# A change to a kernel

A Trainium2 kernel in raw Bass. Each change is traced through the code before it is run; then its result is given, and at the end why.

## The inputs

From the reference program:

~~~python
kernel_name = 'mk_decoder_postln_d1_seqx_r8_675d49'
~~~

The reference program's inputs, by name, type and shape:

~~~text
x: float32 [4, 256, 256]
itok_BxS_13_99985: int32 [4, 256]
ctx_2048: float32 [4, 256, 256]
L0_attn_q_proj: float32 [256, 256]
L0_attn_k_proj: float32 [256, 256]
L0_attn_v_proj: float32 [256, 256]
L0_attn_o_proj: float32 [256, 256]
L0_ffn_Wr: float32 [256, 4]
L0_ffn_br: float32 [4]
L0_ffn_Wg: float32 [4, 256, 1024]
L0_ffn_Wu: float32 [4, 256, 1024]
L0_ffn_Wd: float32 [4, 1024, 256]
~~~

## The kernel

This version passes the check below. Parts that the changes do not touch are left out, as marked.

~~~python
from contextlib import ExitStack
import numpy as np
import concourse.bass as bass
import concourse.mybir as mybir
F32, F16, BF16, I32 = mybir.dt.float32, mybir.dt.float16, mybir.dt.bfloat16, mybir.dt.int32
ALU, ACT, AX = mybir.AluOpType, mybir.ActivationFunctionType, mybir.AxisListType
P = 128
B, S, D = 4, 256, 256
H, DK = 16, 16
E, F = 4, 1024
T = B * S
NT = T // P
TB = S // P
# ... lines 14 to 16 left out
G = 4
NG = H // G
PAIRS = H // 2
STEPS = B * NG
AHEAD = NG + 1
SLOT = 64
ROW = D + 2
VOCAB_PART = 12500 // E
W_SCALE = 256.0
# ... lines 26 to 29 left out
PARTS = ((0, 7), (7, NS))
PART_BANK = (6, 1)
# ... lines 32 to 35 left out
CH = 1024
NCTX = E * NK * D // CH
# ... lines 38 to 44 left out
def build(nc, x_tok, xT, ids, wqkvT, woT, ctxT, Wr, br, Wf, out):
    ctx = ExitStack()
    with ctx:
        def sb(name, shape, dt):
            return ctx.enter_context(nc.sbuf_tensor(name, shape, dt))
        def sem(name):
            return ctx.enter_context(nc.semaphore(name))
# ... lines 52 to 59 left out
        identH = sb("identH", [P, P], F16)
        identB = sb("identB", [P, P], BF16)
        before = sb("before", [P, P], F16)
# ... lines 63 to 73 left out
        ids_sb = sb("ids_sb", [P, NT], I32)
        ge = sb("ge", [P, E + 1, NT], F32)
        oh = sb("oh", [P, NS, E], F16)
        cnt = sb("cnt", [P, E, NS], F32)
        run = sb("run", [P, E, NS], F32)
        over = sb("over", [P, E, NT], F32)
# ... lines 80 to 107 left out
        def carve(shape, dt):
            n = int(np.prod(shape))
            size = n * (4 if dt in (F32, I32) else 2)
            a = arena[:, at[0] // 4:(at[0] + size) // 4]
            at[0] += size
            assert at[0] <= ARENA, at[0]
            if dt != F32:
                a = a.bitcast(dt)
            names = "abcd"[:len(shape)]
            return a.rearrange(f"p ({' '.join(names)}) -> p {' '.join(names)}", **dict(zip(names, shape)))
        wqkv_hi = carve([NK, 3 * D], F16)
        wqkv_lo = carve([NK, 3 * D], F16)
        wo_hi = carve([NK, D], F16)
        wo_lo = carve([NK, D], F16)
        QT = [carve([H, S], F16) for _ in range(2)]
        KT = [carve([PAIRS, S], F16) for _ in range(2)]
        tail = E * EW - (H + PAIRS) * S
        QT.append(wf_hi[:, tail:tail + H * S].rearrange("p (h t) -> p h t", h=H))
        KT.append(wf_hi[:, tail + H * S:].rearrange("p (h t) -> p h t", h=PAIRS))
        Qs = [carve([H, 4, DK], F16) for _ in range(2)]
        Ks = [carve([H, 4, DK], F16) for _ in range(2)]
        Vs = carve([NT, H, 2 * DK + 2], F16)
        Pf = carve([3, G * P], F32)
        Ph = [carve([3, G * P], F16) for _ in range(2)]
# ... lines 132 to 142 stand in the diff
        X2 = carve([NS, ROW], F32)
        a_hi = [carve([NK, P], F16) for _ in range(2)]
        a_lo = [carve([NK, P], F16) for _ in range(2)]
        sg = carve([F], F32)
        hh = carve([F], F32)
        h_hi = carve([NF, P], F16)
        h_lo = carve([NF, P], F16)
        x2T = carve([NK, P], F32)
        xrow = carve([D], F32)
        res = [carve([D], F32) for _ in range(2)]
        fin = [carve([D], F32) for _ in range(2)]
        late = [carve([CH], F32) for _ in range(LATE)]
        ps = ctx.enter_context(nc.psum_tensor("ps", [P, 8, 512], F32))
        def ps16(k, rows=slice(0, P)):
            return ps[rows, k, :].bitcast(F16)
        sorted2 = nc.dram_tensor("sorted2", [NS * P, ROW], F32, kind="Internal").ap()
        sorted3 = nc.dram_tensor("sorted3", [NR3, ROW], F32, kind="Internal").ap()
        in_ids, in_wo, in_xtok, in_r = (sem(n) for n in ("in_ids", "in_wo", "in_xtok", "in_r"))
        in_wqkv = [sem(f"in_wqkv{k}") for k in range(NK)]
        in_xT = [sem(f"in_xT{b}") for b in range(B)]
        in_ch = [sem(f"in_ch{r}") for r in range(RING)]
        in_late = [sem(f"in_late{r}") for r in range(LATE)]
        const_z, const_r, const_s, const_m, const_q2, fillrow = (sem(n) for n in (
            "const_z", "const_r", "const_s", "const_m", "const_q2", "fillrow"))
        filled = sem("filled")
# ... lines 168 to 175 stand in the diff
            "oT_rdy", "oT_hi", "oT_lo", "wo_rdy", "res1", "bn1", "mv1", "rs1", "x1_rdy"))
        link_v, link_g = sem("link_v"), sem("link_g")
        oh_rdy, cnt_rdy, cnt_sb, pos_rdy, tile_rdy = (sem(n) for n in ("oh_rdy", "cnt_rdy", "cnt_sb", "pos_rdy", "tile_rdy"))
        scat2, scat3 = sem("scat2"), sem("scat3")
        scat_out = [sem(f"scat_out{i}") for i in range(2)]
        ld2 = [sem(f"ld2_{i}") for i in range(NS)]
        ld3 = [sem(f"ld3_{i}") for i in range(PEEL + 2)]
        a2T, a2hi, a2lo, z_rdy, sg2, h2, h2T, h2hi, h2lo, y2, r2, bn2, mv2, rs2, x2_rdy, x2T_rdy, x2T_sb, lg_rdy = (
            sem(n) for n in ("a2T", "a2hi", "a2lo", "z_rdy", "sg2", "h2", "h2T", "h2hi", "h2lo", "y2", "r2", "bn2", "mv2",
                             "rs2", "x2_rdy", "x2T_rdy", "x2T_sb", "lg_rdy"))
        lg_sb, ex_rdy, w_rdy, row_rdy = (sem(n) for n in ("lg_sb", "ex_rdy", "w_rdy", "row_rdy"))
        p_lo_last = sem("p_lo_last")
        endT, end_hi, end_lo = sem("endT"), sem("end_hi"), sem("end_lo")
        a3T, a3hi, a3lo, gu_a, gu_b, sg3, h3, h3T, h3hi, h3lo, y3, r3, bn3, mv3, ve3, xrow_rdy, rs3, f3 = (
            sem(n) for n in ("a3T", "a3hi", "a3lo", "gu_a", "gu_b", "sg3", "h3", "h3T", "h3hi", "h3lo", "y3",
# ... lines 191 to 196 left out
        def bank_mT(b):
            return 7 if b == 0 else 6
        def stacked_at(step):
            return 2 * TB + step // 2 if step % 2 == 0 and 2 * TB + step // 2 < NT else None
        def projected_at(step):
            return 2 * TB + (step + 1) // 2 if step % 2 == 1 and 2 * TB + (step + 1) // 2 < NT else None
# ... lines 203 to 225 left out
        def _(sp):
            sp.dma_start(ids_sb[:, :], ids).then_inc(in_ids, 16)
            sp.dma_start(xT_st[:, :, 0:S], xT[:, :, 0:S]).then_inc(in_xT[0], 16)
            for k in range(NK):
                sp.dma_start(wqkv_st[:, k], wqkvT[:, k]).then_inc(in_wqkv[k], 16)
            for b in range(1, B):
                sp.dma_start(xT_st[:, :, b * S:(b + 1) * S], xT[:, :, b * S:(b + 1) * S]).then_inc(in_xT[b], 16)
            sp.dma_start(wo_st, woT).then_inc(in_wo, 16)
            sp.dma_start(X1[:, :, 0:D], x_tok).then_inc(in_xtok, 16)
            sp.dma_start(wr_sb[:, :, :], Wr).then_inc(in_r, 16)
            sp.dma_start(br_sb[:, :], br.partition_broadcast(P)).then_inc(in_r, 16)
            sp.wait_ge(fillrow, 1)
            for scratch, rows in ((sorted2, NS * P), (sorted3, NR3)):
                sp.dma_start(scratch.rearrange("(n p) d -> p n d", p=P),
                             fill[:, :].unsqueeze(1).to_broadcast([P, rows // P, ROW])).then_inc(filled, 16)
            def load(n):
                if n < RING:
                    if n * CH < NK * T:
                        sp.wait_ge(x_lo, B)
                    else:
                        sp.wait_ge(w_lo, NK + 1)
                elif n >= NCH - LATE:
                    sp.wait_ge(res1, NT)
                else:
                    sp.wait_ge(c_lo, n - RING + 1)
                c = ORDER[n]
                src = (ctxT[:, c * CH:(c + 1) * CH] if c < NCTX else
                       Wf[:, (c - NCTX) * CH:(c - NCTX + 1) * CH])
                dst, arrived, _ = staged(n)
                sp.dma_start(dst, src).then_inc(arrived, 16)
            def max_rows(b):
# ... lines 257 to 265 stand in the diff
                if step % NG == NG - 2 and step + 2 < STEPS:
                    max_rows(step // NG + 1)
                while n < min(step + RING, NCH - LATE):
                    load(n)
                    n += 1
# ... lines 271 to 273 left out
            sp.wait_ge(scat2, 16 * NT)
            for i in range(NS):
                sp.dma_start(XS[:, i, :], sorted2[i * P:(i + 1) * P, :]).then_inc(ld2[i], 16)
# ... lines 277 to 279 left out
            sp.wait_ge(row_rdy, 1)
            for i in range(NS):
                row = sp.value_load(row_i[0:1, i:i + 1], min_val=0, max_val=NR3 - P)
                if i == 0:
                    sp.wait_ge(scat3, 16 * NS)
                sp.dma_start(XS[:, i, :], sorted3[bass.ds(row, P), :]).then_inc(ld3[min(i, PEEL + 1)], 16)
        @block.gpsimd
        def _(pool):
            g = nc.gpsimd
            links = [0]
            def link(ins):
                links[0] += 1
                ins.then_inc(link_g, 1)
                pool.wait_ge(link_g, links[0])
# ... lines 294 to 303 left out
            g.memset(identH[:, :].bitcast(F32), 0.0)
            link(g.memset(before[:, :].bitcast(F32), 0.0))
            g.memset(reset[:, :, 0:1], 0.0)
            g.memset(reset_e[:, :, 0:1], 0.0)
            g.affine_select(out=before[:, :], in_=before[:, :], compare_op=ALU.is_ge, fill=1.0,
                            base=0, pattern=[[-1, P]], channel_multiplier=1).then_inc(const_r, 1)
            for j in range(2):
                g.memset(Qs[j][:, :, 3, :], 0.0)
                g.memset(Ks[j][:, :, 3, :], 0.0)
# ... lines 313 to 319 stand in the diff
            link(g.memset(maskS[:, :, :].bitcast(F32), 0.0))
            g.affine_select(out=identB[:, :], in_=identB[:, :], compare_op=ALU.not_equal, fill=1.0,
                            base=0, pattern=[[-1, P]], channel_multiplier=1)
            g.affine_select(out=maskS[:, :, :], in_=maskS[:, :, :], compare_op=ALU.is_ge, fill=NEG,
                            base=0, pattern=[[0, G], [-1, P]], channel_multiplier=1).then_inc(const_m, 1)
            g.memset(identF[:, :], 0.0)
            link(g.memset(maskT[:, :, :].bitcast(F32), 0.0))
            g.affine_select(out=identF[:, :], in_=identF[:, :], compare_op=ALU.not_equal, fill=1.0,
                            base=0, pattern=[[-1, P]], channel_multiplier=1)
            g.affine_select(out=maskT[:, :, :], in_=maskT[:, :, :], compare_op=ALU.is_ge, fill=NEG,
                            base=0, pattern=[[0, G], [1, P]], channel_multiplier=-1).then_inc(const_m, 1)
# ... lines 331 to 337 stand in the diff
            g.memset(X1[:, :, D + 1:D + 2], 0.0)
            link(g.iota(X1[:, :, D], pattern=[[P, NT]], base=0, channel_multiplier=1,
                        allow_small_or_imprecise_dtypes=True))
            def inv_std(var, n, out_sem):
                link(g.tensor_scalar(veps[:, 0:n], var, EPS, None, ALU.add))
# ... lines 343 to 347 left out
                    g.indirect_dma_start(sorted2[:, :], bass.IndirectOffsetOnAxis(ap=pos_i[:, tt:tt + 1], axis=0),
                                         X1[:, tt, :], None, bounds_check=NS * P - 1,
                                         oob_is_err=False).then_inc(scat2, 16)
            for n in range(STEPS):
                b, gr = divmod(n, NG)
# ... lines 353 to 363 stand in the diff
                        pool.wait_ge(pos_rdy, 1)
                    scatter2(n - 3 * NG - 1)
            pool.wait_ge(mv1, NT - TB)
            inv_std(mv[:, :, 1], TB, rs1)
            scatter2(B - 2)
            pool.wait_ge(mv1, NT)
            inv_std(mv[:, :, 1], TB, rs1)
            scatter2(B - 1)
            for i in range(NS):
                pool.wait_ge(mv2, i + 1)
                link(g.tensor_scalar(veps[:, i % 2:i % 2 + 1], mv[:, i % 2, 1:2], EPS, None, ALU.add))
# ... lines 375 to 397 left out
        def _(act):
            a = nc.scalar
            def split_hi(n):
                src, arrived, value = staged(n)
                act.wait_ge(arrived, value)
                if ORDER[n] < NCTX:
                    act.wait_ge(proj_v, NT)
                a.activation(chunk_dst(ORDER[n], True), src, ACT.Copy, scale=W_SCALE).then_inc(c_hi, 1)
            def x_split(b):
                act.wait_ge(in_xT[b], 16)
                a.activation(xTv_hi[:, :, b * S:(b + 1) * S], xT_st[:, :, b * S:(b + 1) * S],
                             ACT.Copy).then_inc(x_hi, 1)
            def proj_hi(tt):
# ... lines 411 to 418 left out
                rep = [P, H, 2, DK]
                a.activation(Ks[j][:, :, 0:3:2, :], qk[:, 1].unsqueeze(2).to_broadcast(rep), ACT.Copy,
                             scale=1 / W_SCALE).then_inc(qkv_hi, 1)
                a.activation(Qs[j][:, :, 0:2, :], qk[:, 0].unsqueeze(2).to_broadcast(rep), ACT.Copy,
                             scale=1 / W_SCALE).then_inc(qkv_hi, 1)
                act.wait_ge(proj_v, tt + 1)
                a.activation(Vs[:, tt, :, 0:DK],
                             ps[:, bank_v(tt), 0:D].rearrange("p (h c) -> p h c", h=H), ACT.Copy,
                             scale=1 / W_SCALE).then_inc(qkv_hi, 1)
            def q_odds(tt):
                b, j = divmod(tt, TB)
                act.wait_ge(qT_rdy, tt + 1)
                a.activation(QT[b % 3][SLOT:P, 1::2, j * P:(j + 1) * P],
                             ps16(bank_qT(tt), slice(SLOT, P)).rearrange("p (h t) -> p h t", h=PAIRS),
                             ACT.Copy).then_inc(q_odd, 1)
            x_split(0)
            for k in range(NK):
                act.wait_ge(in_wqkv[k], 16)
                a.activation(wqkv_hi[:, k], wqkv_st[:, k], ACT.Copy, scale=W_SCALE).then_inc(w_hi, 1)
# ... lines 438 to 452 stand in the diff
                    act.wait_ge(wo_rdy, TB * b)
                a.activation(OT_hi, ps[:, 7, :].rearrange("p (j k t) -> p j k t", j=TB, k=NK),
                             ACT.Copy).then_inc(oT_hi, 1)
            proj_hi(0)
            proj_hi(1)
# ... lines 458 to 466 left out
            a.activation(wo_hi, wo_st, ACT.Copy, scale=W_SCALE).then_inc(w_hi, 1)
            n = 0
            for step in range(STEPS):
                b, g = divmod(step, NG)
# ... lines 471 to 475 left out
                if stacked_at(step) is not None:
# ... lines 477 to 480 left out
                if projected_at(step) is not None:
                    proj_hi(projected_at(step))
            o_hi(B - 1)
            def exps_router(part):
                first, last = PARTS[part]
                act.wait_ge(lg_sb, part + 1)
                a.activation(ex[:, first:last, :], lg[:, first:last, :], ACT.Exp).then_inc(ex_rdy, 1)
# ... lines 488 to 490 left out
            for s in range(NS + 6):
# ... lines 492 to 501 left out
                if 0 <= i < NS:
# ... lines 503 to 505 left out
                    a.activation(sg[:, 0:D], ps[:, 2, 0:D], ACT.Silu, scale=1 / W_SCALE).then_inc(sg2, 1)
# ... lines 507 to 533 left out
            def silu(i, half):
# ... lines 535 to 537 left out
                a.activation(sg[:, half * 512:(half + 1) * 512], ps[:, 2 * half, :], ACT.Silu,
                             scale=1 / W_SCALE).then_inc(sg3, 1)
# ... lines 540 to 568 left out
        def _(dve):
            v = nc.vector
            links = [0]
            def link(ins):
                links[0] += 1
                ins.then_inc(link_v, 1)
                dve.wait_ge(link_v, links[0])
            def split_lo(n):
                dve.wait_ge(c_hi, n + 1)
                v.scalar_tensor_tensor(out=chunk_dst(ORDER[n], False), in0=staged(n)[0], scalar=W_SCALE,
                                       in1=chunk_dst(ORDER[n], True), op0=ALU.mult,
                                       op1=ALU.subtract).then_inc(c_lo, 1)
            def slot_tiles(which, n):
                link(v.tensor_tensor(over[:, :, :], run[:, :, n - 1:n].to_broadcast([P, E, NT]),
                                     steps[:, 0:NT].unsqueeze(1).to_broadcast([P, E, NT]), ALU.is_gt))
                link(v.reduce_sum(nt_e[:, :], over[:, :, :], AX.X))
                link(v.tensor_tensor_scan(end_e[:, :], reset[:, 0, 1:1 + E], nt_e[:, :], 0.0, ALU.mult, ALU.add))
                link(v.tensor_tensor(tile_ge[:, :, :], tiles[:, :].unsqueeze(2).to_broadcast([P, NS, E - 1]),
                                     end_e[:, 0:E - 1].unsqueeze(1).to_broadcast([P, NS, E - 1]), ALU.is_ge))
                link(v.reduce_sum(tile_e[:, :], tile_ge[:, :, :], AX.X))
                v.tensor_copy(tile_i[:, which, :], tile_e[:, :]).then_inc(tile_rdy, 1)
            def running():
                link(v.tensor_tensor_scan(run[:, :, :].rearrange("p e i -> p (e i)"),
                                          reset[:, :, :].rearrange("p e i -> p (e i)"),
                                          cnt[:, :, :].rearrange("p e i -> p (e i)"), 0.0, ALU.mult, ALU.add))
            def counts():
                dve.wait_ge(cnt_rdy, 1)
                v.tensor_copy(cum[:, 0:NT, :], ps[:, 7, 0:NT * E].rearrange("p (i e) -> p i e", e=E))
                v.tensor_copy(cnt[:, :, 0:NT], ps[:, 7, 256:256 + NT * E].rearrange("p (i e) -> p e i", e=E)
                              ).then_inc(cnt_sb, 1)
            def slots():
                link(v.tensor_tensor(base_e[:, :], end_e[:, :], nt_e[:, :], ALU.subtract))
                link(v.tensor_tensor(run[:, :, 0:NT], run[:, :, 0:NT], cnt[:, :, 0:NT], ALU.subtract))
                link(v.scalar_tensor_tensor(out=run[:, :, 0:NT], in0=base_e[:, :].unsqueeze(2).to_broadcast([P, E, NT]),
                                            scalar=float(P), in1=run[:, :, 0:NT], op0=ALU.mult, op1=ALU.add))
                link(v.tensor_tensor(where[:, 0:NT, :], cum[:, 0:NT, :],
                                     run[:, :, 0:NT].rearrange("p e i -> p i e"), ALU.add))
                link(v.tensor_tensor(where[:, 0:NT, :], where[:, 0:NT, :], oh[:, 0:NT, :], ALU.mult))
                link(v.reduce_sum(pos[:, 0:NT], where[:, 0:NT, :], AX.X))
                v.tensor_copy(pos_i[:, 0:NT], pos[:, 0:NT]).then_inc(pos_rdy, 1)
            def logits(part):
# ... lines 610 to 615 left out
                link(v.tensor_tensor(lg[:, r, :], ps[:, PART_BANK[part], 0:n * E].rearrange("p (i e) -> p i e", e=E),
                                     br_sb[:, :].unsqueeze(1).to_broadcast([P, n, E]), ALU.add))
                link(v.tensor_reduce(top[:, r], lg[:, r, :], AX.X, ALU.max))
                v.tensor_tensor(lg[:, r, :], lg[:, r, :], top[:, r].unsqueeze(2).to_broadcast([P, n, E]),
                                ALU.subtract).then_inc(lg_sb, 1)
            def top_expert(part):
                r = slice(*PARTS[part])
                n = r.stop - r.start
                dve.wait_ge(lg_sb, part + 1)
                link(v.tensor_scalar(ohf[:, r, :], lg[:, r, :], 0.0, None, ALU.is_ge))
                link(v.tensor_tensor_scan(where[:, r, :].rearrange("p i e -> p (i e)"),
                                          reset_e[:, r, :].rearrange("p i e -> p (i e)"),
                                          ohf[:, r, :].rearrange("p i e -> p (i e)"), 0.0, ALU.mult, ALU.add))
                link(v.scalar_tensor_tensor(out=ohf[:, r, :], in0=where[:, r, :], scalar=1.0, in1=ohf[:, r, :],
                                            op0=ALU.is_equal, op1=ALU.mult))
                v.tensor_tensor(oh[:, r, :], ohf[:, r, :], valid[:, r].unsqueeze(2).to_broadcast([P, n, E]),
                                ALU.mult).then_inc(oh_rdy, 1)
            def top_weight(part):
                r = slice(*PARTS[part])
                dve.wait_ge(ex_rdy, part + 1)
                v.tensor_scalar(off[:, r], valid[:, r], -NOWHERE, NOWHERE, ALU.mult, ALU.add)
                link(v.reduce_sum(top[:, r], ex[:, r, :], AX.X))
                link(v.reciprocal(top[:, r], top[:, r]))
                v.tensor_scalar(X2[:, r, D + 1], top[:, r], 1 / W_SCALE, None, ALU.mult).then_inc(w_rdy, 1)
            def places(part):
                first, last = PARTS[part]
                r, n = slice(first, last), last - first
                dve.wait_ge(cnt_rdy, part + 2)
                dve.wait_ge(scat2, 16 * NT)
                v.tensor_copy(cnt[:, :, r], ps[:, PART_BANK[part], 256:256 + n * E].rearrange("p (i e) -> p e i", e=E))
                link(v.tensor_tensor(cum[:, r, :], ps[:, PART_BANK[part], 0:n * E].rearrange("p (i e) -> p i e", e=E),
                                     region[:, :].unsqueeze(1).to_broadcast([P, n, E]), ALU.add))
                running()
                link(v.tensor_tensor(cum[:, r, :], cum[:, r, :], cnt[:, :, r].rearrange("p e i -> p i e"),
                                     ALU.subtract))
                link(v.tensor_tensor(where[:, r, :], cum[:, r, :],
                                     run[:, :, r].rearrange("p e i -> p i e"), ALU.add))
                link(v.tensor_tensor(where[:, r, :], where[:, r, :], oh[:, r, :], ALU.mult))
                link(v.reduce_sum(pos[:, r], where[:, r, :], AX.X))
                v.tensor_tensor(pos_i[:, r], pos[:, r], off[:, r], ALU.add).then_inc(pos_rdy, 1)
            def tile_rows():
                link(v.tensor_scalar(jump[:, :], nt_e[:, :], float(-P), float(T), ALU.mult, ALU.add))
                link(v.tensor_tensor(tile_ge[:, :, :], tile_ge[:, :, :],
                                     jump[:, 0:E - 1].unsqueeze(1).to_broadcast([P, NS, E - 1]), ALU.mult))
                link(v.reduce_sum(tile_row[:, :], tile_ge[:, :, :], AX.X))
# ... lines 661 to 664 left out
            for e in range(1, E):
                ins = v.tensor_scalar(ge[:, e, :], ids_sb[:, :], float(e * VOCAB_PART), None, ALU.is_ge)
            link(ins)
            v.tensor_tensor(oh[:, 0:NT, :].rearrange("p i e -> p e i"), ge[:, 0:E, :], ge[:, 1:E + 1, :],
                            ALU.subtract).then_inc(oh_rdy, 1)
            def x_low(b):
                dve.wait_ge(x_hi, b + 1)
                t = slice(b * S, (b + 1) * S)
                v.tensor_tensor(xTv_lo[:, :, t], xT_st[:, :, t], xTv_hi[:, :, t], ALU.subtract).then_inc(x_lo, 1)
            x_low(0)
            for k in range(NK):
                dve.wait_ge(w_hi, k + 1)
# ... lines 677 to 688 stand in the diff
                vv = ps[:, bank_v(tt), 0:D].rearrange("p (h c) -> p h c", h=H)
                for n, (lo, src, hi) in enumerate((
                        (Ks[j][:, :, 1, :], qk[:, 1], Ks[j][:, :, 0, :]),
                        (Qs[j][:, :, 2, :], qk[:, 0], Qs[j][:, :, 0, :]),
                        (Vs[:, tt, :, DK:2 * DK], vv, Vs[:, tt, :, 0:DK]))):
                    dve.wait_ge(qkv_hi, 3 * tt + (2, 2, 3)[n])
                    v.scalar_tensor_tensor(out=lo, in0=src, scalar=1 / W_SCALE, in1=hi,
                                           op0=ALU.mult, op1=ALU.subtract).then_inc(qkv_lo, 1)
            def stacks(tt):
                b, j = divmod(tt, TB)
                dve.wait_ge(kT_rdy, tt + 1)
                v.tensor_copy(KT[b % 3][:, :, j * P:(j + 1) * P],
                              ps16(bank_kT(tt)).rearrange("p (h t) -> p h t", h=PAIRS)).then_inc(kT_done, 1)
                dve.wait_ge(qT_rdy, tt + 1)
                v.tensor_copy(QT[b % 3][0:SLOT, 0::2, j * P:(j + 1) * P],
                              ps16(bank_qT(tt), slice(0, SLOT)).rearrange("p (h t) -> p h t", h=PAIRS)
# ... lines 705 to 750 stand in the diff
                    dve.wait_ge(wo_rdy, TB * b)
                v.tensor_tensor(OT_lo, ps[:, 7, :].rearrange("p (j k t) -> p j k t", j=TB, k=NK), OT_hi,
                                ALU.subtract).then_inc(oT_lo, 1)
            def residual(b):
                for j in range(TB):
# ... lines 756 to 758 left out
                    v.scalar_tensor_tensor(out=X1[:, tt, 0:D], in0=ps[:, 7, j * D:(j + 1) * D], scalar=1 / W_SCALE,
                                           in1=X1[:, tt, 0:D], op0=ALU.mult, op1=ALU.add).then_inc(res1, 1)
# ... lines 761 to 771 left out
            def norm1(b):
                dve.wait_ge(rs1, b + 1)
                for j in range(TB):
                    tt = TB * b + j
                    dve.wait_ge(mv1, tt + 1)
                    v.tensor_scalar(X1[:, tt, 0:D], X1[:, tt, 0:D], mv[:, j, 0:1], rstd[:, j:j + 1],
                                    ALU.subtract, ALU.mult).then_inc(x1_rdy, 1)
            proj_lo(0)
            proj_lo(1)
            stacks(0)
            stacks(1)
            proj_lo(2)
            maxima(0, 0)
# ... lines 785 to 791 stand in the diff
            stacks(3)
            x_low(2)
            maxima(1, 0)
            x_low(3)
            dve.wait_ge(w_hi, NK + 1)
            v.scalar_tensor_tensor(out=wo_lo, in0=wo_st, scalar=W_SCALE, in1=wo_hi,
                                   op0=ALU.mult, op1=ALU.subtract).then_inc(w_lo, 1)
            proj_lo(2 * TB)
            n = 0
            for step in range(STEPS):
# ... lines 802 to 809 stand in the diff
                    outputs(*divmod(step - 1, NG))
# ... lines 811 to 817 stand in the diff
                    if g == 3:
                        residual(b - 1)
                        if b < B - 1:
                            stats1(b - 1)
                    elif g == 0 and b >= 2:
                        norm1(b - 2)
                if stacked_at(step) is not None:
                    stacks(stacked_at(step))
                if 1 <= step < STEPS - 1 and n < ATT_CHUNKS:
                    split_lo(n)
# ... lines 828 to 839 stand in the diff
            o_lo(B - 1)
            split_lo(n)
            n += 1
            residual(B - 1)
            stats1(B - 1)
            norm1(B - 1)
# ... lines 846 to 849 left out
            for s in range(NS + 6):
                for part, (_, last) in enumerate(PARTS[:-1]):
# ... lines 852 to 854 left out
                    elif s == last + 7:
                        top_weight(part)
                        places(part)
                if s < NS:
                    dve.wait_ge(a2hi, s + 1)
                    v.tensor_tensor(a_lo[s % 2], ps[:, 0, 0:D].rearrange("p (k t) -> p k t", k=NK),
                                    a_hi[s % 2], ALU.subtract).then_inc(a2lo, 1)
                j = s - 3
                if 0 <= j < NS:
# ... lines 864 to 866 left out
                    v.scalar_tensor_tensor(out=res[j % 2], in0=ps[:, (4, 7)[j % 2], 0:D], scalar=inv,
                                           in1=XS[:, j, 0:D], op0=ALU.mult, op1=ALU.add).then_inc(r2, 1)
                i = s - 1
                if 0 <= i < NS:
# ... lines 871 to 873 left out
                    v.scalar_tensor_tensor(out=hh[:, 0:D], in0=ps[:, 2, 0:D], scalar=inv, in1=sg[:, 0:D],
                                           op0=ALU.mult, op1=ALU.mult).then_inc(h2, 1)
# ... lines 876 to 879 left out
                if 0 <= i < NS:
                    dve.wait_ge(h2hi, i + 1)
                    v.tensor_tensor(h_lo[:, 0:NK], ps[:, 3, 0:D].rearrange("p (k t) -> p k t", k=NK),
                                    h_hi[:, 0:NK], ALU.subtract).then_inc(h2lo, 1)
# ... lines 884 to 887 left out
                if 0 <= i < NS:
                    dve.wait_ge(rs2, i + 1)
                    v.tensor_scalar(X2[:, i, 0:D], res[i % 2], mv[:, i % 2, 0:1], rstd[:, i % 2:i % 2 + 1],
                                    ALU.subtract, ALU.mult).then_inc(x2_rdy, 1)
# ... lines 892 to 896 left out
            slot_tiles(1, NS)
# ... lines 898 to 901 left out
            def x_lo3(i, p):
                dve.wait_ge(a3hi, i + 1)
                v.tensor_tensor(a_lo[p], ps[:, 6, 0:D].rearrange("p (k t) -> p k t", k=NK),
                                a_hi[p], ALU.subtract).then_inc(a3lo, 1)
            def gated(i, half):
# ... lines 907 to 909 left out
                v.scalar_tensor_tensor(out=hh[:, half * 512:(half + 1) * 512], in0=ps[:, 2 * half + 1, :], scalar=inv,
                                       in1=sg[:, half * 512:(half + 1) * 512],
                                       op0=ALU.mult, op1=ALU.mult).then_inc(h3, 1)
            def h_lo3(i):
                dve.wait_ge(h3hi, i + 1)
                v.tensor_tensor(h_lo, ps[:, 4:6, :].rearrange("p c (k t) -> p (c k) t", t=P), h_hi,
                                ALU.subtract).then_inc(h3lo, 1)
            def statistics(i, p, scattered):
                row = XS[:, bass.ds(i, 1), :].rearrange("p o d -> p (o d)")
# ... lines 919 to 921 left out
                v.scalar_tensor_tensor(out=res[p], in0=ps[:, 7, 0:D], scalar=row[:, D + 1:D + 2],
                                       in1=row[:, 0:D], op0=ALU.mult, op1=ALU.add).then_inc(r3, 1)
# ... lines 924 to 928 left out
            def finish(i, p):
                dve.wait_ge(rs3, i + 1)
                dve.wait_ge(mv3, i + 1)
                v.tensor_scalar(fin[p], res[p], mv[:, p, 0:1], rstd[:, p:p + 1],
                                ALU.subtract, ALU.mult).then_inc(f3, 1)
# ... lines 934 to 951 left out
            for c in range(2):
                dve.wait_ge(end_hi, c + 1)
                v.tensor_tensor(h_lo[:, 4 * c:4 * c + 4], ps[:, 4 + c, :].rearrange("p (k t) -> p k t", t=P),
                                h_hi[:, 4 * c:4 * c + 4], ALU.subtract).then_inc(end_lo, 1)
# ... lines 956 to 959 left out
        def _(pe):
            t = nc.tensor
            def count(bank, first, last):
# ... lines 963 to 965 left out
                t.matmul(ps[:, bank, 256:256 + n], ones[:, :], onehot, start=True, stop=True).then_inc(cnt_rdy, 1)
            def three(dst, x_h, x_l, w_h, w_l, nk):
                for k in range(nk):
                    for m, (xs, ws) in enumerate(((x_h, w_h), (x_h, w_l), (x_l, w_h))):
                        last = t.matmul(dst, xs(k), ws(k), start=(k == 0 and m == 0), stop=(k == nk - 1 and m == 2))
                return last
            def keep_warm(n, moving, bank=6):
                for _ in range(n):
                    t.matmul(ps[:, bank, 0:moving.shape[-1]], ones[:, :], moving, start=True, stop=True)
            pe.wait_ge(const_r, 1)
            pe.wait_ge(oh_rdy, 1)
            count(7, 0, NT)
            def qkv(tt):
                tok = slice(tt * P, (tt + 1) * P)
# ... lines 980 to 983 left out
                if tt == 2 * TB:
                    pe.wait_ge(mT_done, 1)
                elif tt == NT - 1:
                    pe.wait_ge(oT_lo, 1)
                elif tt > 2 * TB:
# ... lines 989 to 992 left out
            def stack_T(tt):
                j = tt % 2
                pe.wait_ge(qkv_lo, 3 * tt + 3)
                for a in range(PAIRS):
                    last = t.transpose(ps16(bank_kT(tt))[:, a * P:(a + 1) * P],
                                       Ks[j][:, 2 * a:2 * a + 2].rearrange("p h s c -> p (h s c)"), identH[:, :])
                last.then_inc(kT_rdy, 1)
                for a in range(PAIRS):
                    last = t.transpose(ps16(bank_qT(tt))[:, a * P:(a + 1) * P],
                                       Qs[j][:, 2 * a:2 * a + 2].rearrange("p h s c -> p (h s c)"), identH[:, :])
                last.then_inc(qT_rdy, 1)
            def scores(b, g):
                n = NG * b + g
                q, k = QT[b % 3], KT[b % 3]
                step = n - AHEAD
                if step >= 0:
                    if step == 0:
                        pe.wait_ge(qkv_lo, 3 * 2 * TB + 2)
                    elif stacked_at(step - 1) is not None:
                        pe.wait_ge(kT_done, stacked_at(step - 1) + 1)
                    elif projected_at(step - 1) is not None:
# ... lines 1014 to 1018 left out
                if n >= 1:
                    pe.wait_ge(maxed, 2 * n - 1)
                for bank, qt, kt in ((0, 0, 0), (1, 1, 0), (2, 1, 1)):
                    if bank == 1 and n >= 1:
                        pe.wait_ge(maxed, 2 * n)
                    diag = qt == kt
                    if diag:
                        t.matmul(ps[:, bank, :], identB[:, :], maskS[:, :, :].rearrange("p a k -> p (a k)"),
                                 start=True, stop=False)
                    for i in range(G):
                        h = G * g + i
                        last = t.matmul(ps[:, bank, i * P:(i + 1) * P], q[:, h, qt * P:(qt + 1) * P],
                                        k[:, h // 2, kt * P:(kt + 1) * P], start=not diag,
                                        stop=(not diag) or i == G - 1)
# ... lines 1033 to 1053 stand in the diff
                                 start=True, stop=False)
                    for i in range(G):
                        h = G * g + i
# ... lines 1057 to 1066 stand in the diff
                    pe.wait_ge(p_lo_last, 1)
                if n >= 1:
                    pe.wait_ge(o_read, n)
                w = 2 * DK + 1
                for i in range(G):
                    h = G * g + i
                    for qt, parts in ((0, ((0, 0),)), (1, ((1, 0), (2, 1)))):
                        dst = ps[:, 6, (qt * G + i) * w:(qt * G + i + 1) * w]
                        todo = [(p, c, kt) for c, kt in parts for p in (Ph, Pl)]
                        for m, (p, c, kt) in enumerate(todo):
                            last = t.matmul(dst, p[n % 2][:, c, i * P:(i + 1) * P],
# ... lines 1078 to 1080 left out
            def out_T(b):
                pe.wait_ge(o_norm, NG * (b + 1))
                if b == 0:
                    pe.wait_ge(q_even, NT - 1)
                    pe.wait_ge(q_odd, NT - 1)
                else:
                    pe.wait_ge(res1, TB * b)
                for j in range(TB):
                    for k in range(NK):
                        last = t.transpose(ps[:, 7, j * D + k * P:j * D + (k + 1) * P],
                                           On[:, j, k * P:(k + 1) * P], identF[:, :])
                last.then_inc(oT_rdy, 1)
            def out_project(b):
                pe.wait_ge(oT_lo, b + 1)
                if b == 0:
                    pe.wait_ge(w_lo, NK + 1)
                    pe.wait_ge(q_even, NT)
                    pe.wait_ge(q_odd, NT)
# ... lines 1099 to 1106 left out
            pe.wait_ge(cnt_sb, 1)
# ... lines 1108 to 1117 left out
            scores(0, 3)
            stack_T(2)
            max_rows(0)
            stack_T(3)
            for step in range(STEPS):
# ... lines 1123 to 1128 stand in the diff
                    scores_T(b, g)
                if g == 3 and b + 1 < B:
                    max_rows(b + 1)
                if b >= 1 and g == 1:
                    out_T(b - 1)
                if step == 0:
                    scores(1, 0)
                    pe.wait_ge(x_lo, 3)
                    pe.wait_ge(maxed, 2 * NG + 1)
                    qkv(2 * TB)
                    scores_T(0, 1)
                if step + AHEAD < STEPS:
                    scores(*divmod(step + AHEAD, NG))
                if step >= 1:
                    values(*divmod(step - 1, NG))
                if b >= 1 and g == 3:
                    out_project(b - 1)
                if stacked_at(step) is not None:
                    pe.wait_ge(maxed, 2 * (step + AHEAD) + 1)
                    stack_T(stacked_at(step))
                if projected_at(step) is not None:
                    pe.wait_ge(x_lo, projected_at(step) // TB + 1)
                    pe.wait_ge(maxed, 2 * (step + AHEAD) + 1)
                    qkv(projected_at(step))
            values(B - 1, NG - 1)
            out_T(B - 1)
            out_project(B - 1)
            pe.wait_ge(tile_rdy, 1)
            experts = [pe.value_load(tile_i[0:1, 0, i:i + 1], min_val=0, max_val=E - 1) for i in range(NS)]
            pe.wait_ge(res1, NT)
            pe.wait_ge(x1_rdy, NT)
            keep_warm(2 * WARM_GAP, wf_hi[:, 0:512])
            for s in range(NS + 7):
# ... lines 1162 to 1205 left out
                if 0 <= i < NS:
# ... lines 1207 to 1210 left out
                    bank, col = PART_BANK[part], i - PARTS[part][0]
# ... lines 1212 to 1336 left out
~~~

## The check

Each version is built for the chip and then run in the instruction-level simulator with its race detector on. The run must end, and the outputs must be finite and agree with the reference within bounds. A version can fail by a data race, a semaphore race, a deadlock, NaN or inf, wrong values, a read of memory that it has not written, or a refusal by the build. The simulator fills memory that was never written with NaN and refuses most reads of bytes that still belong to an earlier tile. The race detector takes semaphore waits and drains, with what follows from them, as order. Queue order serves between TensorE's matmuls and transposes, except in the row-tile case below; on another engine it does not order a compute instruction's write after an earlier compute instruction's read, whatever the distance. It also counts as data races, when nothing orders them, two engines on one PSUM bank and 32-partition quadrant, reads included; two matmuls from different row tiles of one tiling mode into one bank and quadrant; and two Pool instructions in which different Q7 cores both read or both write the same 16 partitions, the cores being counted from each operand's start partition. A wait on an engine's compute instruction covers its earlier compute instructions. Most reads of SBUF or PSUM bytes last written under another tensor's name are refused, padding included.

## Change 1, to the kernel above

~~~diff
--- before.py
+++ after.py
@@ -132,11 +132,9 @@
         Pl = [carve([3, G * P], F16) for _ in range(2)]
         On = carve([TB, D], F32)
         Oa = carve([TB * G, DK], F32)
-        Or = carve([TB * G], F32)
         OT_hi = carve([TB, NK, P], F16)
         OT_lo = carve([TB, NK, P], F16)
-        Mx = carve([TB, 2, PAIRS], F32)
-        Mn = carve([TB * 2, 2, PAIRS], F16)
+        Mn = [carve([TB, 2, PAIRS], F16) for _ in range(2)]
         mT = carve([S], F16)
         at[0] = 0
         XS = carve([NS, ROW], F32)
@@ -168,8 +166,8 @@
         w_hi, w_lo, x_hi, x_lo, c_hi, c_lo = (sem(n) for n in ("w_hi", "w_lo", "x_hi", "x_lo", "c_hi", "c_lo"))
         proj_qk, proj_v, qkv_hi, qkv_lo = (sem(n) for n in ("proj_qk", "proj_v", "qkv_hi", "qkv_lo"))
         kT_rdy, qT_rdy, kT_done, q_even, q_odd = (sem(n) for n in ("kT_rdy", "qT_rdy", "kT_done", "q_even", "q_odd"))
-        s_rdy, maxed, m_neg, mT_rdy, mT_done, m_row = (sem(n) for n in (
-            "s_rdy", "maxed", "m_neg", "mT_rdy", "mT_done", "m_row"))
+        s_rdy, maxed, mT_rdy, mT_done, m_row = (sem(n) for n in (
+            "s_rdy", "maxed", "mT_rdy", "mT_done", "m_row"))
         st_rdy, exped, p_lo, av_rdy, o_read, o_norm = (sem(n) for n in (
             "st_rdy", "exped", "p_lo", "av_rdy", "o_read", "o_norm"))
         oT_rdy, oT_hi, oT_lo, wo_rdy, res1, bn1, mv1, rs1, x1_rdy = (sem(n) for n in (
@@ -257,9 +255,8 @@
                 sp.wait_ge(mT_done, b + 1)
                 for par in range(2):
                     row = par * SLOT + 3 * DK
-                    src = par * 2 * PAIRS
-                    sp.dma_start(QT[b % 3][row:row + 2, par::2, :],
-                                 mT[src:src + 2 * PAIRS, :]).then_inc(m_row, 16)
+                    sp.dma_start(QT[b % 3][row:row + 1, par::2, :],
+                                 mT[par * PAIRS:(par + 1) * PAIRS, :]).then_inc(m_row, 16)
             max_rows(0)
             n = 0
             for step in range(STEPS):
@@ -313,7 +310,7 @@
             link(g.affine_select(out=identH[:, :], in_=identH[:, :], compare_op=ALU.not_equal, fill=1.0,
                                  base=0, pattern=[[-1, P]], channel_multiplier=1))
             for j in range(2):
-                last = g.memset(Ks[j][:, :, 3, 0:2], 1.0)
+                last = g.memset(Ks[j][:, :, 3, 0:1], 1.0)
             last.then_inc(const_s, 1)
             g.memset(identB[:, :].bitcast(F32), 0.0)
             g.memset(Vs[:, :, :, 2 * DK:2 * DK + 2], 1.0)
@@ -331,7 +328,9 @@
             pool.wait_ge(const_m, 2)
             link(g.memset(QT[2][SLOT:P, 0::2, :].bitcast(F32), 0.0))
             g.memset(QT[2][0:SLOT, 1::2, :].bitcast(F32), 0.0).then_inc(const_q2, 1)
-            pool.wait_ge(const_q2, 1)
+            link(g.memset(QT[1][SLOT:P, 0::2, :].bitcast(F32), 0.0))
+            g.memset(QT[1][0:SLOT, 1::2, :].bitcast(F32), 0.0).then_inc(const_q2, 1)
+            pool.wait_ge(const_q2, 2)
             link(g.memset(fill[:, :], 0.0))
             g.memset(fill[:, D:D + 1], PAD_TOKEN).then_inc(fillrow, 1)
             g.memset(minus_half[:, :], -0.5)
@@ -353,11 +352,14 @@
                 if gr == 0 and b >= 2:
                     pool.wait_ge(mv1, TB * (b - 1))
                     inv_std(mv[:, :, 1], TB, rs1)
-                pool.wait_ge(exped, 2 * n + 2)
+                pool.wait_ge(exped, 4 * n + 2)
                 if n >= 2:
                     pool.wait_ge(av_rdy, n - 1)
-                c = slice(0, 3 if n < STEPS - 1 else 1)
-                g.tensor_tensor(Pl[n % 2][:, c], Pf[:, c], Ph[n % 2][:, c], ALU.subtract).then_inc(p_lo, 1)
+                g.tensor_tensor(Pl[n % 2][:, 0], Pf[:, 0], Ph[n % 2][:, 0], ALU.subtract).then_inc(p_lo, 1)
+                if n < STEPS - 1:
+                    pool.wait_ge(exped, 4 * n + 4)
+                    for c in range(1, 3):
+                        g.tensor_tensor(Pl[n % 2][:, c], Pf[:, c], Ph[n % 2][:, c], ALU.subtract).then_inc(p_lo, 1)
                 if n >= 3 * NG + 1 and n - 3 * NG - 1 < B - 2:
                     if n == 3 * NG + 1:
                         pool.wait_ge(filled, 32)
@@ -438,15 +440,20 @@
             x_split(1)
             def exps(b, g):
                 n = NG * b + g
-                act.wait_ge(st_rdy, n + 1)
+                act.wait_ge(st_rdy, 2 * n + 1)
                 if n >= 2:
                     act.wait_ge(av_rdy, n - 1)
-                a.activation(Ph[n % 2], ps[:, 3:6, :], ACT.Exp, scale=DK ** -0.5).then_inc(exped, 1)
+                a.activation(Ph[n % 2][:, 0], ps[:, 3, :], ACT.Exp, scale=DK ** -0.5).then_inc(exped, 1)
                 if g == 1 and b >= 1:
                     o_hi(b - 1)
                 if n >= 1:
-                    act.wait_ge(p_lo, n)
-                a.activation(Pf, ps[:, 3:6, :], ACT.Exp, scale=DK ** -0.5).then_inc(exped, 1)
+                    act.wait_ge(p_lo, 3 * (n - 1) + 1)
+                a.activation(Pf[:, 0], ps[:, 3, :], ACT.Exp, scale=DK ** -0.5).then_inc(exped, 1)
+                act.wait_ge(st_rdy, 2 * n + 2)
+                a.activation(Ph[n % 2][:, 1:3], ps[:, 4:6, :], ACT.Exp, scale=DK ** -0.5).then_inc(exped, 1)
+                if n >= 1:
+                    act.wait_ge(p_lo, 3 * n)
+                a.activation(Pf[:, 1:3], ps[:, 4:6, :], ACT.Exp, scale=DK ** -0.5).then_inc(exped, 1)
             def o_hi(b):
                 act.wait_ge(oT_rdy, b + 1)
                 if b >= 1:
@@ -677,12 +684,13 @@
                 v.scalar_tensor_tensor(out=wqkv_lo[:, k], in0=wqkv_st[:, k], scalar=W_SCALE, in1=wqkv_hi[:, k],
                                        op0=ALU.mult, op1=ALU.subtract).then_inc(w_lo, 1)
             counts()
-            for q in QT[0:2]:
-                v.memset(q[SLOT:P, 0::2, :].bitcast(F32), 0.0)
-                ins = v.memset(q[0:SLOT, 1::2, :].bitcast(F32), 0.0)
-                if q is QT[0]:
-                    x_low(1)
-            ins.then_inc(const_z, 1)
+            v.memset(QT[0][SLOT:P, 0::2, :].bitcast(F32), 0.0)
+            v.memset(QT[0][0:SLOT, 1::2, :].bitcast(F32), 0.0).then_inc(const_z, 1)
+            x_low(1)
+            dve.wait_ge(cnt_sb, 1)
+            running()
+            slot_tiles(0, NT)
+            slots()
             def proj_lo(tt):
                 j = tt % 2
                 qk = ps[:, bank_qk(tt), :].rearrange("p (s h c) -> p s h c", s=2, h=H)
@@ -705,46 +713,36 @@
                               ).then_inc(q_even, 1)
             def maxima(b, g):
                 n = NG * b + g
-                dst = Mx[:, :, :, 2 * g:2 * g + 2].rearrange("p t r a -> p t a r")
-                if g == 0 and b >= 1:
-                    dve.wait_ge(m_neg, b)
+                dst = Mn[b % 2][:, :, :, 2 * g:2 * g + 2].rearrange("p t r a -> p t a r")
                 dve.wait_ge(s_rdy, 2 * n + 1)
                 v.tensor_reduce(dst[:, 0], ps[:, 0, :].rearrange("p (a r k) -> p a r k", a=2, r=2),
-                                AX.X, ALU.max).then_inc(maxed, 1)
+                                AX.X, ALU.max, negate=True).then_inc(maxed, 1)
                 dve.wait_ge(s_rdy, 2 * n + 2)
                 v.tensor_reduce(dst[:, 1],
                                 ps[:, 1:3, :].rearrange("p c (a r k) -> p (a r) c k", a=2, r=2),
-                                AX.XY, ALU.max).then_inc(maxed, 1)
-            def negate(b):
-                m = Mx.rearrange("p t r a -> p (t r) a")
-                dve.wait_ge(maxed, 2 * NG * (b + 1))
-                if b >= 1:
-                    dve.wait_ge(mT_rdy, b)
-                link(v.tensor_scalar(Mn[:, :, 0, :], m, -1.0, None, ALU.mult))
-                v.scalar_tensor_tensor(out=Mn[:, :, 1, :], in0=m, scalar=-1.0, in1=Mn[:, :, 0, :],
-                                       op0=ALU.mult, op1=ALU.subtract).then_inc(m_neg, 1)
+                                AX.XY, ALU.max, negate=True).then_inc(maxed, 1)
             def max_T(b):
                 dve.wait_ge(mT_rdy, b + 1)
                 if b >= 1:
                     dve.wait_ge(m_row, 32 * b)
-                v.tensor_copy(mT[0:4 * PAIRS, :], ps16(bank_mT(b), slice(0, 4 * PAIRS))[:, 0:S]).then_inc(mT_done, 1)
+                v.tensor_copy(mT[0:2 * PAIRS, :], ps16(bank_mT(b), slice(0, 2 * PAIRS))[:, 0:S]).then_inc(mT_done, 1)
             def outputs(b, g):
                 n = NG * b + g
                 o = ps[:, 6, 0:TB * G * (2 * DK + 1)].rearrange("p (a c) -> p a c", c=2 * DK + 1)
                 dve.wait_ge(av_rdy, n + 1)
                 if n >= 1:
                     dve.wait_ge(o_norm, n)
-                v.reciprocal(Or, o[:, :, 2 * DK])
+                inv_sum = ps[:, 6, 272:272 + TB * G]
+                v.reciprocal(inv_sum, o[:, :, 2 * DK])
                 v.tensor_reduce(Oa, o[:, :, 0:2 * DK].rearrange("p a (s c) -> p a c s", s=2),
                                 AX.X, ALU.add).then_inc(o_read, 1)
                 dve.wait_ge(o_read, n + 1)
                 if g == 0 and b >= 1:
                     dve.wait_ge(oT_rdy, b)
-                dst = On[:, :, g * G * DK:(g + 1) * G * DK]
-                for q in range(TB):
-                    ins = v.tensor_tensor(dst[:, q].rearrange("p (a c) -> p a c", c=DK), Oa[:, q * G:(q + 1) * G, :],
-                                          Or[:, q * G:(q + 1) * G].unsqueeze(2).to_broadcast([P, G, DK]), ALU.mult)
-                ins.then_inc(o_norm, 1)
+                dst = On[:, :, g * G * DK:(g + 1) * G * DK].rearrange("p q (a c) -> p q a c", c=DK)
+                v.tensor_tensor(dst, Oa.rearrange("p (q a) c -> p q a c", q=TB),
+                                inv_sum.rearrange("p (q a) -> p q a", q=TB).unsqueeze(3)
+                                .to_broadcast([P, TB, G, DK]), ALU.mult).then_inc(o_norm, 1)
             def o_lo(b):
                 dve.wait_ge(oT_hi, b + 1)
                 if b >= 1:
@@ -785,7 +783,6 @@
             maxima(0, 1)
             maxima(0, 2)
             maxima(0, 3)
-            negate(0)
             max_T(0)
             proj_lo(3)
             stacks(2)
@@ -802,8 +799,6 @@
                 b, g = divmod(step, NG)
                 if step + AHEAD < STEPS:
                     maxima(*divmod(step + AHEAD, NG))
-                if g == 2 and b + 1 < B:
-                    negate(b + 1)
                 if step >= 1:
                     if b >= 1 and g == 1:
                         o_lo(b - 1)
@@ -811,7 +806,7 @@
                 if g == 2 and b + 1 < B:
                     max_T(b + 1)
                 if step == STEPS - 1:
-                    dve.wait_ge(exped, 2 * STEPS)
+                    dve.wait_ge(exped, 4 * STEPS)
                     v.tensor_tensor(Pl[step % 2][:, 1:3], Pf[:, 1:3], Ph[step % 2][:, 1:3],
                                     ALU.subtract).then_inc(p_lo_last, 1)
                 if b >= 1:
@@ -828,12 +823,6 @@
                     n += 1
                 if projected_at(step) is not None:
                     proj_lo(projected_at(step))
-                if step == 3 * NG - 1:
-                    dve.wait_ge(cnt_sb, 1)
-                    running()
-                    slot_tiles(0, NT)
-                elif step == 3 * NG:
-                    slots()
             outputs(B - 1, NG - 1)
             stats1(B - 2)
             norm1(B - 2)
@@ -1033,21 +1022,23 @@
                     if bank != 1:
                         last.then_inc(s_rdy, 1)
             def max_rows(b):
-                pe.wait_ge(m_neg, b + 1)
+                pe.wait_ge(maxed, 2 * NG * (b + 1))
                 if b >= 1:
                     pe.wait_ge(o_read, NG * b - 2)
                 for qt in range(TB):
-                    last = t.transpose(ps16(bank_mT(b), slice(0, 4 * PAIRS))[:, qt * P:(qt + 1) * P],
-                                       Mn[:, 2 * qt:2 * qt + 2].rearrange("p r s a -> p (r s a)"), identH[:, :])
+                    last = t.transpose(ps16(bank_mT(b), slice(0, 2 * PAIRS))[:, qt * P:(qt + 1) * P],
+                                       Mn[b % 2][:, qt].rearrange("p r a -> p (r a)"), identH[:, :])
                 last.then_inc(mT_rdy, 1)
             def scores_T(b, g):
                 n = NG * b + g
                 q, k = QT[b % 3], KT[b % 3]
                 if g == 0:
                     pe.wait_ge(m_row, 32 * (b + 1))
-                if n >= 1:
-                    pe.wait_ge(exped, 2 * n)
                 for bank, kt, qt in ((3, 0, 0), (4, 0, 1), (5, 1, 1)):
+                    if n >= 1 and bank == 3:
+                        pe.wait_ge(exped, 4 * n - 2)
+                    elif n >= 1 and bank == 4:
+                        pe.wait_ge(exped, 4 * n)
                     diag = qt == kt
                     if diag:
                         t.matmul(ps[:, bank, :], identB[:, :], maskT[:, :, :].rearrange("p a k -> p (a k)"),
@@ -1057,10 +1048,11 @@
                         last = t.matmul(ps[:, bank, i * P:(i + 1) * P], k[:, h // 2, kt * P:(kt + 1) * P],
                                         q[:, h, qt * P:(qt + 1) * P], start=not diag,
                                         stop=(not diag) or i == G - 1)
-                last.then_inc(st_rdy, 1)
+                    if bank != 4:
+                        last.then_inc(st_rdy, 1)
             def values(b, g):
                 n = NG * b + g
-                pe.wait_ge(p_lo, n + 1)
+                pe.wait_ge(p_lo, 3 * n + (3 if n < STEPS - 1 else 1))
                 if g == 2 and b + 1 < B:
                     pe.wait_ge(mT_done, b + 2)
                 if n == STEPS - 1:
@@ -1123,6 +1115,7 @@
                 b, g = divmod(step, NG)
                 if step == 0:
                     pe.wait_ge(const_m, 2)
+                    pe.wait_ge(const_q2, 2)
                     for e in (kT_done, q_even, q_odd):
                         pe.wait_ge(e, 2 * TB)
                 if step != 1:
~~~

### Trace

1. The hunks, in order.
 - Buffers: `Or` and `Mx` leave. `Mn` becomes two F16 `[TB, 2, PAIRS]` buffers.
 - Semaphores: `m_neg` leaves.
 - SP `max_rows`: one row of QT per parity, from 8 partitions of `mT`.
 - Pool constants: `Ks` ones shrink to one column. QT[1] zeros move to Pool, and `const_q2` reaches 2.
 - Pool p_lo: 3 increments per step, 1 in the last. `exped` thresholds become 4n+2 and 4n+4.
 - ACT exps: four activations, over bank 3 and then banks 4-5.
 - DVE start: QT[0] zeros only, and `running`, `slot_tiles(0, NT)`, `slots` come early.
 - DVE maxima: negated straight into `Mn[b % 2]`; `negate` is gone; `max_T` copies 16 partitions.
 - DVE outputs: `inv_sum` lives in PSUM bank 6, columns 272 to 279; one `tensor_tensor` replaces TB of them.
 - PE: `max_rows`, `scores_T`, `values` thresholds, and a `const_q2` wait at step 0.

2. Shrunk row maxima. Does row 49 still need a value? `Ks[j][:, :, 3, :]` is zeroed and only column 0 set to 1.0, so K row 48 is 1 and row 49 is 0. `Qs` slot 3 is zero, so Q row 49 is zero too. The fp16-rounded negated maximum is the same for every key of a query, and the ones column of `Vs` sums the same exponentials, so the ratio keeps its value. Shapes: `mT[par * PAIRS:(par + 1) * PAIRS, :]` is 8 by 256, and `QT[...][row:row + 1, par::2, :]` is 1 by 8 by 256. For `(r a)` with r the parity, source rows 0-7 are even heads and 8-15 odd ones. They agree.

3. `Mn` ordering. Is the buffer rewritten while a transpose still reads it? `Mn[b % 2]` is next written by `maxima(b + 2, 0)`, which waits `s_rdy` from `scores(b + 2, 0)`, issued at step 4b+3. `max_rows(b)` is issued at step 4b-1 (before the loop for b = 0), earlier on the PE queue. A wait on an engine's compute instruction covers its earlier compute instructions. For read after write, `pe.wait_ge(maxed, 2 * NG * (b + 1))` asks for all eight maxima of batch b, replacing the chain through `m_neg`; this closes.

4. `exped` and `p_lo` counts.
 - n = 0: ACT raises `exped` to 1 (Ph part 0), 2 (Pf part 0), 3 (Ph parts 1-2), 4 (Pf parts 1-2). Pool waits 2, then 4, and raises `p_lo` to 1, 2, 3. `values` waits 3.
 - n = 1: ACT waits `p_lo` 1 before Pf part 0 and 3 before Pf parts 1-2. `scores_T` waits `exped` 2 for bank 3 and 4 for bank 4.
 - n = 15: Pool reaches 46, and `values` waits 3*15+1 = 46 plus `p_lo_last`; DVE waits `exped` 64.
 `st_rdy` rises after bank 3 and after bank 5, so 2n+1 and 2n+2 are met. Each threshold is supplied by a single ordered producer, and no cycle appears.

5. QT[1] zeros on Pool. Could a score read them early? `scores(1, 0)` is issued at step 0 after `pe.wait_ge(const_q2, 2)`, and `stacks` writes only the other halves (0:64 even, 64:128 odd). Closed. QT[0] still signals `const_z`.

6. Early `slots`. `counts` raises `cnt_sb`, and the following wait on it covers the `cnt` and `cum` copies. `reset` is set on Pool before `const_r`, which PE awaited before the matmul that raises `cnt_rdy`. The writers of `steps` and `tiles` are in left-out lines, so nothing is claimed about them.

7. `inv_sum` legality. Do the bytes collide with matmul data? `values` writes 8 groups of 33 columns, 0 to 263; the reciprocal writes 272 to 279, within the 512 columns of bank 6. The write is fp32. The final `tensor_tensor` has one PSUM input, `inv_sum`, the other being `Oa` in SBUF. Bytes are disjoint and each operand is legal. `o_read` is raised by the reduce, after the reciprocal, and the DVE waits for it, so its own read of `inv_sum` is ordered.

8. Who else touches bank 6 while that `tensor_tensor` runs? Before the change, the operations after `o_read` read `Oa` and `Or`, both in SBUF, so `o_read` meant that DVE had finished with bank 6. Now the multiplication, issued after `dve.wait_ge(o_read, n + 1)`, reads `ps[:, 6, 272:280]` on all 128 partitions and signals only `o_norm`. On PE, `values` guards bank 6 by
 `if n >= 1: pe.wait_ge(o_read, n)`
 and then writes `dst = ps[:, 6, ...]`.
 Take n = 1: `values(0, 1)` waits `o_read` 1, which the reduce of `outputs(0, 0)` raises. The multiplication of `outputs(0, 0)` starts from that same count. The two then proceed on two engines in one bank and all four quadrants.

9. Does another wait of PE order them?
 - `values(0, 1)` waits `p_lo` 6, from Pool, whose chain runs through `exped` and `st_rdy`; none comes from `outputs(0, 0)`.
 - At step 2, PE first issues `scores(1, 3)` with n = 7, waiting `maxed` 13 and 14, from `maxima(1, 2)`. DVE issued that in its step 1 before `outputs(0, 0)`, so it covers nothing of the multiplication.
 - `scores_T(0, 2)` waits `exped` only.
 - `o_norm` is awaited on PE in `out_T` alone. At step 4b+1 this orders `values(4b)`; it does nothing for n = 1, 2 or 3.
 The wait on `maxed` 2(step+AHEAD)+1 comes after `values` in a step, but from the next maxima, still before `outputs(step - 1)`. Nothing printed closes it. The PSUM page of the Trainium skill puts the guard at bank and quadrant, not address, so disjoint columns do not help.

10. The same gap for `max_rows`: at step 3 it writes bank 6 for b = 1 after `o_read` 2, while the multiplication of `outputs(0, 1)` may still read `inv_sum`. It is a second instance of the same fault.

11. Weighing. Maxima, exponent splitting and zero fills hold on the printed lines. The one fault is the PSUM read of `inv_sum` after `o_read` was released to PE. The missing order exists on every schedule, first between `outputs(0, 0)` and `values(0, 1)`. Numbers in bank 6 stay intact, so values would not reveal it; the race detector, which counts a PE write and a DVE read in one bank and quadrant, should report it. Forecast: a data race on PSUM bank 6.

Verdict before the run: it fails with a data race (chance of passing: 4 in 100).

### Result

The version failed with a data race.

~~~text
PsumBankConflict: PSUM bank conflict (core 0): PE WRITE(ps) and the earlier DVE READ(ps) both use PSUM bank 6, partitions 0-31, and nothing orders them: the earlier instruction is DVE instruction #83 and engine PE is only synchronized with DVE instructions through #82.
Prior Instruction I-1376 : DVE TensorTensor wait:S[o_read]>=2 out=[dt.float32@arena_set+17088:[[18376, 128], [256, 2], [1, 64]]] in=[dt.float32@arena_set+17536:[[18376, 128], [1, 128]], dt.float32@ps_set+3344:[[4096, 128], [1, 8], [0, 16]]] op=AluOpType.mult  update:S[o_norm]++1
Current Instruction I-2645 :  PE Matmult wait:S[o_read]>=2 out=[dt.float16@ps_set+6144:[[8192, 16], [1, 128]]] in=[dt.float16@identH_set:[[128, 128], [1, 128]], dt.float16@arena_set+36384:[[36752, 128], [1, 16]]] start_tensor_calc=True stop_tensor_calc=True is_transpose=True tile_size=(128, 32) tile_position=(0, 0) 
~~~

## Trying a fix

Step 10 found this pair: `max_rows(1)` waits `o_read` 2, through DVE #82, while multiplication #83 reads `inv_sum` at `ps_set+3344`, bank 6 column 272. Both PE guards, here and in step 8's `values`, must await `o_norm`, which covers that read.

~~~diff
--- before.py
+++ after.py
@@ -1025,5 +1025,5 @@
                 pe.wait_ge(maxed, 2 * NG * (b + 1))
                 if b >= 1:
-                    pe.wait_ge(o_read, NG * b - 2)
+                    pe.wait_ge(o_norm, NG * b - 2)
                 for qt in range(TB):
                     last = t.transpose(ps16(bank_mT(b), slice(0, 2 * PAIRS))[:, qt * P:(qt + 1) * P],
@@ -1059,5 +1059,5 @@
                     pe.wait_ge(p_lo_last, 1)
                 if n >= 1:
-                    pe.wait_ge(o_read, n)
+                    pe.wait_ge(o_norm, n)
                 w = 2 * DK + 1
                 for i in range(G):
~~~

Each `outputs` raises `o_norm` once, by its last access to bank 6, so the old counts stay right. The new risk is a cycle: the multiplication of batch b, g = 0 waits `oT_rdy` b, but PE issues `out_T(b - 1)` at step 4b+1, before `values` at step 4b+2 needs that count. `max_rows(b)` needs only outputs that DVE issues a step earlier. Left-out users of bank 6 or of the early slot tables remain the main doubt. Chance of passing: 86 in 100.

The patched version passed the check.

The pass confirms that both waits on `o_norm` close the order without a deadlock in the simulator; the patched version was not run on a chip. The patch cures the fault and gives up the overlap of PE's next writes to bank 6, and of what PE issues behind them, with the multiplication. The cause's "must await `o_norm`" is too strong: a semaphore of any name raised by that read or by a later DVE compute instruction would serve too. `o_read` itself could not simply be moved there, because the multiplication waits for it. The `values` line was not tested alone, so its need is unproven.

## Why change 1 failed

The deciding rule is that two engines may not use one PSUM bank and quadrant at once, disjoint columns included. It stands in the check and on the Trainium skill's PSUM page. Before the change the reciprocals lay in SBUF, in `Or`, so DVE had left the bank by `o_read`.

A chip can be harmed too, when the two overlap in time: that page says a TensorE write meeting a VectorE read in one bank and quadrant raises `PSUM_COLLISION`, and colliding reads mostly return wrong data.

The trace in hindsight. Steps 8 and 10 decided it; step 10 names the exact pair reported.

Step 11 is false in "first between `outputs(0, 0)` and `values(0, 1)`": the report names `outputs(0, 1)` and `max_rows(1)`, though PE issues `values(0, 1)` a step earlier. Likely the left-out body of `elif projected_at(step - 1) is not None:` in `scores(1, 3)` orders the earlier pair, through tile 5's `proj_lo`, which DVE issues after `outputs(0, 0)`. Step 9 passed over that branch, so its verdict for n = 1 rested on left-out lines. Step 8's closing sentence, that the two proceed together for n = 1, likely falls with it.

Step 11's "values would not reveal it" can hold only for the simulator: on a chip the colliding read of `inv_sum` can return wrong data.

Step 5 credits `stacks` with both halves of QT. The printed code has it write only the even heads in 0:64, and `q_odds` on ACT writes the odd heads in 64:128, which leaves the step's conclusion standing.

The recounts of 46 for `p_lo`, 64 for `exped` and columns 272 to 279 hold. The patched version's pass settles the doubts in steps 2 to 7 for the simulator.

To carry over. When an operand moves from SBUF into a PSUM bank, find each semaphore that lets another engine into the same bank and quadrant. Check that it, or another wait on the same path, covers the last instruction that now uses them. Disjoint columns give no protection.
